# A change to a kernel

A Trainium2 kernel in raw Bass. Each change is traced through the code before it is run; then its result is given, and at the end why.

## The inputs

From the reference program:

~~~python
kernel_name = 'mk_macaron_d1_jaxref_r8_110c62'
~~~

The reference program's inputs, by name, type and shape:

~~~text
L0_attn_hidden_states: float32 [1, 2048, 128]
L0_attn_Wq: float32 [128, 128]
L0_attn_Wk: float32 [128, 128]
L0_attn_Wv: float32 [128, 128]
L0_attn_Wg: float32 [128, 128]
L0_attn_Wo: float32 [128, 128]
L0_attn_sk_w1: float32 [128, 16]
L0_attn_sk_w2: float32 [16, 256]
L0_attn_sk_b2: float32 [256]
L0_attn_sv_w1: float32 [128, 16]
L0_attn_sv_w2: float32 [16, 256]
L0_attn_sv_b2: float32 [256]
L0_attn_gnorm_w: float32 [32]
L0_ffn_shared_gate: float32 [256, 128]
L0_ffn_shared_up: float32 [256, 128]
L0_ffn_shared_down: float32 [128, 256]
L0_ffn_gate_w: float32 [8, 128, 256]
L0_ffn_up_w: float32 [8, 128, 256]
L0_ffn_down_w: float32 [8, 256, 128]
L0_ffn_router_w: float32 [8, 128]
L0_ffn_routing_bias: float32 [8]
~~~

## The kernel

This version passes the check below. Parts that the changes do not touch are left out, as marked.

~~~python
from contextlib import ExitStack
import numpy as np
import concourse.bass as bass
from concourse import mybir
ALU = mybir.AluOpType
ACT = mybir.ActivationFunctionType
F32 = mybir.dt.float32
F16 = mybir.dt.float16
BF16 = mybir.dt.bfloat16
U32 = mybir.dt.uint32
AX_X = mybir.AxisListType.X
P = 128
T = 2048
D = 128
NC = T // P
GT = 4
NG = NC // GT
GW = GT * P
ER = 8
E = ER + 1
I = 256
IH = I // P
EW = 3 * I
H = 4
DK = D // H
M = 64
LOW = 16
HM = H * M
EPS = 1e-5
CLAMP = 32.0
XS = 64.0
WS = 64.0
HS = 16.0
WF = 3
SPF = NG * E
C_ID = 0
C_TRI = C_ID + P
C_REST = C_TRI + P
C_HEAD = C_REST + P
C_PAIR = C_HEAD + H
C_IOTA = C_PAIR + 2
C_COS = C_IOTA + ER
C_SIN = C_COS + NC * DK // 2
C_END = C_SIN + NC * DK // 2
# ... lines 45 to 60 left out
def macaron_kernel(nc, x_in, consts, w_ffn, w_router, router_bias, w_qkvg, w_low, w_slots, w_out, gnorm, out):
    x_d = x_in.rearrange("(g c p) d -> g p c d", p=P, c=GT)
    out_d = out.rearrange("(g c p) d -> g p c d", p=P, c=GT)
    with ExitStack() as ctx:
        def sb(name, shape, dt=F32):
            return ctx.enter_context(nc.sbuf_tensor(name, shape, dt))
        def sem(name):
            return ctx.enter_context(nc.semaphore(name))
        x = sb("x", [P, NC, D])
        cst = sb("cst", [P, C_END])
# ... lines 71 to 81 left out
        wqkvg_hi = sb("wqkvg_hi", [P, 4 * D], F16)
        wqkvg_lo = sb("wqkvg_lo", [P, 4 * D], F16)
        wlow_hi = sb("wlow_hi", [P, 2 * LOW], F16)
        wlow_lo = sb("wlow_lo", [P, 2 * LOW], F16)
        wslots_hi = sb("wslots_hi", [P, 2 * HM], F16)
        wslots_lo = sb("wslots_lo", [P, 2 * HM], F16)
        tri16 = sb("tri16", [P, P], BF16)
        rest16 = sb("rest16", [P, P], BF16)
        head16 = sb("head16", [P, H, P], F16)
        ident16 = sb("ident16", [P, P], F16)
        zero16 = sb("zero16", [P, 512], F16)
        wslots = sb("wslots", [P, 2 * HM])
        wo = sb("wo", [P, D])
        gn = sb("gn", [P, D])
        stats = sb("stats", [P, NG, GT, 6])
        mv = sb("mv", [P, NG, GT, 2])
        rstd = sb("rstd", [P, NG, GT])
        shift = sb("shift", [P, NG, GT])
        xn = sb("xn", [P, 2, GT, D])
        xt_hi = sb("xt_hi", [P, T], F16)
# ... lines 102 to 119 left out
        slots = sb("slots", [P, 2, 2 * HM])
        rope_c = sb("rope_c", [P, 2 * D])
        rope_s = sb("rope_s", [P, 2 * D])
        slot_b1 = sb("slot_b1", [P, 2, 2 * HM], BF16)
        slot_r = sb("slot_r", [P, 2 * HM])
        slot_b2 = sb("slot_b2", [P, 2, 2 * HM], BF16)
        slot_b3 = sb("slot_b3", [P, 2, 2 * HM], BF16)
        qk = sb("qk", [P, 2, 2 * D])
        qk_hi = sb("qk_hi", [P, 2 * D], F16)
        qk_lo = sb("qk_lo", [P, 2 * D], F16)
        qk_t = sb("qk_t", [P, 2, 4, P], F16)
        q_t = sb("q_t", [P, 2, P])
        q_heads = sb("q_heads", [P, 2, 2, H, P], F16)
        v_all = sb("v_all", [P, NC, D])
        gate_raw = sb("gate_raw", [P, NC, D])
        gates = sb("gates", [P, NC, D])
        state = sb("state", [P, 2, HM + 2 * 2 * DK])
        s_masked = sb("s_masked", [P, 2, H, P])
        slot_inv = sb("slot_inv", [P, 2, 2 * HM])
        slot_ln = sb("slot_ln", [P, 2 * HM])
        slot_i0 = sb("slot_i0", [P, 2 * HM])
        slot_zi = sb("slot_zi", [P, 2 * HM])
        logit = sb("logit", [P, HM])
        logit_min = sb("logit_min", [P, H])
        logit_c = sb("logit_c", [P, HM])
        prob = sb("prob", [P, HM])
        prob_sum = sb("prob_sum", [P, H])
        prob_inv = sb("prob_inv", [P, 2, H])
        pz = sb("pz", [P, HM])
        p_heads = sb("p_heads", [P, 2, 2, 2, P])
        vslot_t = sb("vslot_t", [P, 2, 2, P])
        a_masked = sb("a_masked", [P, H, P])
        o1 = sb("o1", [P, D])
        o_sq = sb("o_sq", [P, D])
        o_ss = sb("o_ss", [P, H])
        o_var = sb("o_var", [P, H])
        o_rstd = sb("o_rstd", [P, H])
        var_e = sb("var_e", [P, NC])
        power = sb("power", [P, NC])
# ... lines 159 to 161 left out
        bank = [ctx.enter_context(nc.psum_tensor(f"bank{b}", [P, 512], F32)) for b in range(8)]
# ... lines 163 to 165 left out
        state_ps, sum_ps, qk_ps, slots_ps, s_ps, c_ps, vturn_ps, oturn_ps = bank
        q_t_ps = qk_ps[:, 0:P]
        qk_t_ps = qk_ps[:, P:3 * P].bitcast(F16)
        logit_ps, o_ps = s_ps[:, 0:HM], c_ps[:, 0:P]
        vslot_t_ps, pz_t_ps = vturn_ps[:, 0:HM], vturn_ps[:, HM:2 * HM]
# ... lines 171 to 180 left out
        stats_done, mv_done, rstd_done, xn_done = sem("stats_done"), sem("mv_done"), sem("rstd_done"), sem("xn_done")
        xt_turned, xt_hi_done, xt_lo_done = sem("xt_turned"), sem("xt_hi_done"), sem("xt_lo_done")
        router_done, z_done, score_done, route_step = sem("router_done"), sem("z_done"), sem("score_done"), sem("route_step")
        gate_done, up_done, silu_done, hmul_done = sem("gate_done"), sem("up_done"), sem("silu_done"), sem("hmul_done")
        hhi_done, hlo_done, down_done, added = sem("hhi_done"), sem("hlo_done"), sem("down_done"), sem("added")
        ones_set, shared_set, power_set = sem("ones_set"), sem("shared_set"), sem("power_set")
        attn_split, consts_cast = sem("attn_split"), sem("consts_cast")
        names = ("low_turned low_hi_done low_lo_done v_projected v_copied g_projected gate_silu gate_ready "
                 "projected slots_done clip_done slots_exp slots_b1 slots_rest slots_b2 slots_b3 rope_parts qk_done "
                 "qk_hi_done qk_lo_done qk_turned qk_t_copied q_t_copied q_spread "
                 "s_done vslot_turned vslot_copied sums_done s_mask_done state_copied logits_done sums_ln sums_guess "
                 "sums_prod sums_inv back_done state_zero "
                 "logit_scaled min_done centred prob_done prob_summed pz_done pinv_done pz_turned p_spread "
                 "a_done a_mask_done o_done o1_done sq_done ss_done o_var_done orstd_done o2_done o3_done o_turned o_copied y_done y_added")
        S = {n: sem(n) for n in names.split()}
        block = ctx.enter_context(nc.Block())
        @block.sync
        def _(sp):
            sp.dma_start(x[:, 0:GT, :], x_d[0]).then_inc(x_loaded[0], 16)
            sp.dma_start(cst[:, :], consts).then_inc(consts_loaded, 16)
            sp.dma_start(wr[:, :], w_router).then_inc(router_loaded, 16)
            sp.dma_start(rbias[:, :], router_bias).then_inc(router_loaded, 16)
# ... lines 203 to 213 left out
        def _(act):
# ... lines 215 to 217 left out
            def tokens(f):
                for g in range(NG):
                    act.wait_ge(shift_done, NG * f + g + 1)
                    if NG * f + g >= 2:
                        act.wait_ge(xt_turned, NG * f + g - 1)
                    for c in range(GT):
                        i = act.activation(xn[:, g % 2, c, :], x[:, g * GT + c, :], ACT.Identity,
                                           bias=shift[:, g, c:c + 1], scale=rstd[:, g, c:c + 1])
                    i.then_inc(xn_done, 1)
                    act.wait_ge(xt_turned, NG * f + g + 1)
                    if f == 1 and g == 0:
                        act.wait_ge(up_done, IH * SPF)
                    if f == 2 and g == 0:
                        act.wait_ge(S["slots_done"], NC)
                    act.activation(xt_hi[:, g * GW:(g + 1) * GW], xt_ps[g % 2][:, :], ACT.Copy,
                                   scale=XS).then_inc(xt_hi_done, 1)
            def step(f, e, g, first):
                s = SPF * f + NG * e + g
                for ih in range(IH):
# ... lines 237 to 240 left out
                    act.activation(gate_s[:, ih, :], gate_ps[ih][:, :], ACT.Silu,
                                   scale=1.0 / (XS * WS)).then_inc(silu_done, 1)
                    act.wait_ge(hmul_done, u + 1)
                    if not (f == 0 and first):
                        act.wait_ge(down_done, 2 * (s - NG) + 2)
                    act.activation(h_hi[:, g, ih, :], h32[:, ih, :], ACT.Copy).then_inc(hhi_done, 1)
            def ffn(f):
                act.wait_ge(z_done, f + 1)
                act.activation(score[:, :, :], score_z[:, :, :], ACT.Sigmoid).then_inc(score_done, 1)
                for g in range(NG):
                    step(f, 0, g, True)
                with act.Fori(1, E) as e:
                    for g in range(NG):
                        step(f, e, g, False)
            def prepare(g):
                act.wait_ge(S["low_turned"], g + 1)
                if g == 0:
                    act.wait_ge(ones_set, 3)
                act.activation(low_hi[0:2 * LOW, g * GW:(g + 1) * GW], low_ps[g % 2], ACT.Copy,
                               scale=1.0 / (XS * WS)).then_inc(S["low_hi_done"], 1)
                act.wait_ge(S["v_projected"], g + 1)
                act.activation(v_all[:, g * GT:(g + 1) * GT, :], v_ps[g % 2][:, :].rearrange("p (c d) -> p c d", d=D), ACT.Copy,
                               scale=1.0 / (XS * WS)).then_inc(S["v_copied"], 1)
                act.wait_ge(S["g_projected"], g + 1)
                act.activation(gate_raw[:, g * GT:(g + 1) * GT, :], g_ps[g % 2][:, :].rearrange("p (c d) -> p c d", d=D), ACT.Silu,
                               scale=1.0 / (XS * WS)).then_inc(S["gate_silu"], 1)
            def front_a(c, p, n):
                act.wait_ge(S["clip_done"], c + 1)
                if n >= 2:
                    act.wait_ge(S["back_done"], c - 1)
                act.activation(slots[:, p, :], clipped[:, p, :], ACT.Exp, scale=1.0 / WS).then_inc(S["slots_exp"], 1)
                act.activation(slot_b1[:, p, :], clipped[:, p, :], ACT.Exp, scale=1.0 / WS).then_inc(S["slots_b1"], 1)
            def front_b(c, p, n):
                act.wait_ge(S["slots_rest"], c + 1)
                act.activation(slot_b2[:, p, :], slot_r[:, :], ACT.Copy).then_inc(S["slots_b2"], 1)
            def front_c(c, p, n):
                act.wait_ge(S["qk_done"], c + 1)
                if n >= 1:
                    act.wait_ge(S["qk_turned"], c)
                act.activation(qk_hi[:, :], qk[:, p, :], ACT.Copy).then_inc(S["qk_hi_done"], 1)
            def front_e(c, p, n):
                act.wait_ge(S["qk_turned"], c + 1)
                if n >= 2:
                    act.wait_ge(S["logits_done"], c - 1)
                    act.wait_ge(S["q_spread"], c - 1)
                act.activation(qk_t[:, p, :, :], qk_t_ps.rearrange("p (a t) -> p a t", a=4), ACT.Copy).then_inc(S["qk_t_copied"], 1)
                act.activation(q_t[:, p, :], q_t_ps, ACT.Copy).then_inc(S["q_t_copied"], 1)
            def mid_d(c, p, n):
                act.wait_ge(S["sums_done"], c + 1)
                if n >= 1:
                    act.wait_ge(S["sums_inv"], c)
                act.activation(slot_ln[:, :], sum_ps[:, :], ACT.Ln).then_inc(S["sums_ln"], 1)
            def mid_e(c, p, n):
                act.wait_ge(S["sums_ln"], c + 1)
                act.activation(slot_i0[:, :], slot_ln[:, :], ACT.Exp, scale=-1.0).then_inc(S["sums_guess"], 1)
            def mid_a(c, p, n):
                act.wait_ge(S["vslot_turned"], c + 1)
                if n >= 2:
                    act.wait_ge(S["a_done"], c - 1)
                act.activation(vslot_t[:, p, :, :], vslot_t_ps.rearrange("p (a b) -> p a b", a=2), ACT.Copy).then_inc(S["vslot_copied"], 1)
            def mid_b(c, p, n):
                if n >= 1:
                    act.wait_ge(S["back_done"], c)
                    if n >= 2:
                        act.wait_ge(S["o_done"], c - 1)
                    act.activation(state[:, p, :], state_ps[:, 0:HM + 4 * DK], ACT.Copy).then_inc(S["state_copied"], 1)
            def mid_c(c, p, n):
                act.wait_ge(S["centred"], c + 1)
                if n >= 1:
                    act.wait_ge(S["pz_done"], c)
                act.activation(prob[:, :], logit_c[:, :], ACT.Exp, scale=-DK ** -0.5).then_inc(S["prob_done"], 1)
            def last_a(c, p, n):
                act.wait_ge(S["o_turned"], c + 1)
                if n >= 1:
                    act.wait_ge(S["y_done"], c)
                act.activation(o_t[:, :], o_t_ps, ACT.Copy).then_inc(S["o_copied"], 1)
            def attn_step(i, n):
                front, mid, last, end = stages(i, n)
                if mid:
                    mid_b(*mid)
                if end:
# ... lines 322 to 329 left out
                    mid_a(*mid)
                if front:
                    front_a(*front)
                if front:
                    front_b(*front)
                if mid:
                    mid_c(*mid)
                if front:
                    front_e(*front)
            tokens(0)
            ffn(0)
            tokens(1)
            for g in range(NG):
                prepare(g)
            act.preload_act_table_set("natural_log_exp_and_others")
            attention(act, attn_step)
            tokens(2)
            ffn(1)
        @block.gpsimd
        def _(pool):
            nc.gpsimd.memset(power[:, :], -0.5).then_inc(power_set, 1)
            nc.gpsimd.memset(low_hi[:, :], 0.0).then_inc(power_set, 1)
            nc.gpsimd.memset(low_lo[:, :], 0.0).then_inc(power_set, 1)
            nc.gpsimd.memset(zero16[:, :], 0.0).then_inc(power_set, 1)
            pool.wait_ge(power_set, 4)
            def root(dst, src, n):
                if n:
                    pool.wait_ge(rstd_done, n)
                nc.gpsimd.tensor_scalar(var_e[:, 0:dst.shape[1]], src, EPS, None, ALU.add).then_inc(var_done, 1)
                pool.wait_ge(var_done, n + 1)
                nc.gpsimd.tensor_tensor(dst, var_e[:, 0:dst.shape[1]], power[:, 0:dst.shape[1]], ALU.pow).then_inc(rstd_done, 1)
            def tokens(f):
                for g in range(NG):
                    pool.wait_ge(mv_done, NG * f + g + 1)
                    if f and g == 0:
                        pool.wait_ge(xn_done, NG * f)
                    root(rstd[:, g, :], mv[:, g, :, 1], NG * f + g)
            tokens(0)
            pool.wait_ge(router_loaded, 32)
            nc.gpsimd.tensor_scalar(wrs[:, :], wr[:, :], WS, None, ALU.mult).then_inc(wscaled, 1)
            pool.wait_ge(wscaled, 1)
            nc.gpsimd.tensor_copy(wr_hi[:, :], wrs[:, :]).then_inc(whi_done, 1)
            pool.wait_ge(whi_done, 1)
            nc.gpsimd.tensor_tensor(wr_lo[:, :], wrs[:, :], wr_hi[:, :], ALU.subtract).then_inc(wr_split, 1)
            for e in range(E):
                pool.wait_ge(experts_loaded[e], 16)
                if e:
                    pool.wait_ge(wlo_done, e)
                nc.gpsimd.tensor_scalar(wsc[:, :], wf[:, e % WF, :], WS, None, ALU.mult).then_inc(wscaled, 1)
                pool.wait_ge(wscaled, e + 2)
                nc.gpsimd.tensor_copy(w_hi[:, e, :], wsc[:, :]).then_inc(whi_done, 1)
                pool.wait_ge(whi_done, e + 2)
                nc.gpsimd.tensor_tensor(w_lo[:, e, :], wsc[:, :], w_hi[:, e, :], ALU.subtract).then_inc(wlo_done, 1)
            def o_root(c, p, n):
                pool.wait_ge(S["o_var_done"], c + 1)
                if n >= 1:
                    pool.wait_ge(S["o3_done"], c)
                nc.gpsimd.tensor_tensor(o_rstd[:, :], o_var[:, :], power[:, 0:H], ALU.pow).then_inc(S["orstd_done"], 1)
            def split(hi, lo, src, scaled, n):
                pool.wait_ge(wlo_done, n)
                nc.gpsimd.tensor_scalar(scaled, src, WS, None, ALU.mult).then_inc(wscaled, 1)
                pool.wait_ge(wscaled, n + 2)
                nc.gpsimd.tensor_copy(hi, scaled).then_inc(whi_done, 1)
                pool.wait_ge(whi_done, n + 2)
                nc.gpsimd.tensor_tensor(lo, scaled, hi, ALU.subtract).then_inc(wlo_done, 1)
            pool.wait_ge(attn_loaded, 80)
            split(wlow_hi[:, :], wlow_lo[:, :], wlow[:, :], wsc[:, 0:2 * LOW], E)
            split(wqkvg_hi[:, :], wqkvg_lo[:, :], wqkvg[:, :], wsc[:, 0:4 * D], E + 1)
            split(wslots_hi[:, :], wslots_lo[:, :], wslots[:, :], wsc[:, 0:2 * HM], E + 2)
            def slot_rests(c, p, n):
                pool.wait_ge(S["slots_b1"], c + 1)
                pool.wait_ge(S["slots_exp"], c + 1)
                if n >= 1:
                    pool.wait_ge(S["slots_b3"], c)
                nc.gpsimd.tensor_tensor(slot_r[:, :], slots[:, p, :], slot_b1[:, p, :], ALU.subtract).then_inc(S["slots_rest"], 1)
                pool.wait_ge(S["slots_b2"], c + 1)
                nc.gpsimd.tensor_tensor(slot_b3[:, p, :], slot_r[:, :], slot_b2[:, p, :], ALU.subtract).then_inc(S["slots_b3"], 1)
            def o_gated(c, p, n):
                pool.wait_ge(S["o1_done"], c + 1)
                if n >= 1:
                    pool.wait_ge(S["o3_done"], c)
                nc.gpsimd.tensor_tensor(o2[:, :], o1[:, :], gates[:, c, :], ALU.mult).then_inc(S["o2_done"], 1)
            def attn_step(i, n):
                front, mid, last, end = stages(i, n)
# ... lines 414 to 420 left out
            for g in range(NG):
                pool.wait_ge(S["gate_silu"], g + 1)
                for c in range(g * GT, (g + 1) * GT):
                    i = nc.gpsimd.tensor_tensor(gates[:, c, :], gate_raw[:, c, :], gn[:, :], ALU.mult)
                i.then_inc(S["gate_ready"], 1)
            pool.wait_ge(S["gate_ready"], NG)
            attention(pool, attn_step)
            tokens(2)
        @block.vector
        def _(dve):
            nc.vector.memset(wts[:, :, 0:1], 0.5 / (WS * HS)).then_inc(shared_set, 1)
            dve.wait_ge(consts_loaded, 16)
            nc.vector.tensor_copy(tri16[:, :], tri).then_inc(ones_set, 1)
            nc.vector.tensor_copy(rest16[:, :], rest)
            nc.vector.tensor_copy(ident16[:, :], ident)
            nc.vector.tensor_copy(head16[:, :, :], cst[:, C_HEAD:C_HEAD + H].unsqueeze(2).broadcast_to([P, H, P])).then_inc(ones_set, 1)
            dve.wait_ge(power_set, 4)
            nc.vector.memset(low_hi[2 * LOW:2 * LOW + 1, :], 1.0).then_inc(ones_set, 1)
            def moments(f, g):
                m = NG * f + g
                if f == 0:
                    dve.wait_ge(x_loaded[g], 16)
                elif g == 0:
                    dve.wait_ge(*((added, 2 * SPF) if f == 1 else (S["y_added"], NC)))
                for c in range(GT):
                    i = nc.vector.bn_stats(stats[:, g, c, :], x[:, g * GT + c, :])
                i.then_inc(stats_done, 1)
                dve.wait_ge(stats_done, m + 1)
                for c in range(GT):
                    i = nc.vector.bn_aggr(mv[:, g, c, :], stats[:, g, c, :])
                i.then_inc(mv_done, 1)
            def centre(f, g):
                dve.wait_ge(rstd_done, NG * f + g + 1)
                if f:
                    dve.wait_ge(xn_done, NG * f)
                nc.vector.scalar_tensor_tensor(shift[:, g, :], mv[:, g, :, 0], -1.0, rstd[:, g, :], ALU.mult,
                                               ALU.mult).then_inc(shift_done, 1)
            def low_part(f, g):
                dve.wait_ge(xt_hi_done, NG * f + g + 1)
                nc.vector.scalar_tensor_tensor(xt_lo[:, g * GW:(g + 1) * GW], xt_ps[g % 2][:, :], XS,
                                               xt_hi[:, g * GW:(g + 1) * GW], ALU.mult,
                                               ALU.subtract).then_inc(xt_lo_done, 1)
            def tokens(f):
                moments(f, 0)
                for g in range(NG):
                    if g + 1 < NG:
                        moments(f, g + 1)
                    centre(f, g)
                    if g:
                        low_part(f, g - 1)
                low_part(f, NG - 1)
            routed = [0]
            def chain(ins):
                routed[0] += 1
                ins.then_inc(route_step, 1)
                dve.wait_ge(route_step, routed[0])
            def route(f):
                dve.wait_ge(router_done, f + 1)
                dve.wait_ge(router_loaded, 32)
                nc.vector.scalar_tensor_tensor(score_z[:, :, :], router_ps.rearrange("p (c e) -> p c e", e=ER),
                                               1.0 / (XS * WS), rbias[:, :].unsqueeze(1).broadcast_to([P, NC, ER]), ALU.mult,
                                               ALU.add).then_inc(z_done, 1)
                dve.wait_ge(score_done, f + 1)
                for c in range(NC):
                    i = nc.vector.max(top[:, c, :], score[:, c, :])
                chain(i)
                for c in range(NC):
                    i = nc.vector.max_index(top_at[:, c, :], top[:, c, :], score[:, c, :])
                chain(i)
                nc.vector.tensor_copy(top_af[:, :, :], top_at[:, :, 0:2])
                chain(nc.vector.tensor_tensor(top_sum[:, :], top[:, :, 0], top[:, :, 1], ALU.add))
                chain(nc.vector.reciprocal(top_inv[:, :], top_sum[:, :]))
                chain(nc.vector.scalar_tensor_tensor(share[:, :, :], top[:, :, 0:2], 0.5 / (WS * HS),
                                                     top_inv[:, :].unsqueeze(2).broadcast_to([P, NC, 2]), ALU.mult, ALU.mult))
                for k in range(2):
                    i = nc.vector.tensor_tensor(pick[:, k, :, :], cst[:, C_IOTA:C_IOTA + ER].unsqueeze(1).broadcast_to([P, NC, ER]),
                                                top_af[:, :, k:k + 1].broadcast_to([P, NC, ER]), ALU.is_equal)
                chain(i)
                for k in range(2):
                    i = nc.vector.tensor_tensor(pick[:, k, :, :], pick[:, k, :, :],
                                                share[:, :, k:k + 1].broadcast_to([P, NC, ER]), ALU.mult)
                chain(i)
                chain(nc.vector.tensor_tensor(wts[:, :, 1:E], pick[:, 0, :, :], pick[:, 1, :, :], ALU.add))
# ... lines 504 to 512 left out
            def hidden(f, u, ih, first):
                dve.wait_ge(silu_done, u + 1)
                dve.wait_ge(up_done, u + 1)
                if not first:
                    dve.wait_ge(hlo_done, u - 1)
                nc.vector.scalar_tensor_tensor(h32[:, ih, :], up_ps[ih][:, :], HS / (XS * WS), gate_s[:, ih, :],
                                               ALU.mult, ALU.mult).then_inc(hmul_done, 1)
            def rest_of(u, g, ih):
                dve.wait_ge(hhi_done, u + 1)
                nc.vector.tensor_tensor(h_lo[:, g, ih, :], h32[:, ih, :], h_hi[:, g, ih, :],
                                        ALU.subtract).then_inc(hlo_done, 1)
# ... lines 524 to 531 left out
            def ffn(f):
                for g in range(NG):
                    step(f, 0, g, None)
                with dve.Fori(1, E) as e:
                    for g in range(NG):
                        step(f, e, g, e - 1)
                rest_of(IH * SPF * (f + 1) - 1, NG - 1, 1)
                for g in (NG - 2, NG - 1):
                    for j in range(2):
                        add_half(f, E - 1, g, j)
            def prepare(g):
                dve.wait_ge(S["low_hi_done"], g + 1)
                nc.vector.scalar_tensor_tensor(low_lo[0:2 * LOW, g * GW:(g + 1) * GW], low_ps[g % 2], 1.0 / (XS * WS),
                                               low_hi[0:2 * LOW, g * GW:(g + 1) * GW], ALU.mult,
                                               ALU.subtract).then_inc(S["low_lo_done"], 1)
# ... lines 547 to 567 left out
            def qk_rest(c, p, n):
                dve.wait_ge(S["qk_hi_done"], c + 1)
                dve.wait_ge(S["qk_done"], c + 1)
                nc.vector.tensor_tensor(qk_lo[:, :], qk[:, p, :], qk_hi[:, :], ALU.subtract).then_inc(S["qk_lo_done"], 1)
            def clip(c, p, n):
                dve.wait_ge(S["slots_done"], c + 1)
                if n >= 2:
                    dve.wait_ge(S["slots_b1"], c - 1)
                nc.vector.tensor_scalar(clipped[:, p, :], slots_ps[:, :], CLAMP * WS, -CLAMP * WS, ALU.min,
                                        ALU.max).then_inc(S["clip_done"], 1)
            def spread_q(c, p, n):
                dve.wait_ge(S["qk_t_copied"], c + 1)
                if n >= 2:
                    dve.wait_ge(S["s_done"], c - 1)
                nc.vector.tensor_tensor(q_heads[:, p, :, :, :], qk_t[:, p, 0:2, :].unsqueeze(2).broadcast_to([P, 2, H, P]),
                                        head16[:, :, :].unsqueeze(1).broadcast_to([P, 2, H, P]),
                                        ALU.mult).then_inc(S["q_spread"], 1)
            def mask_s(c, p, n):
                dve.wait_ge(S["s_done"], c + 1)
                if n >= 2:
                    dve.wait_ge(S["logits_done"], c - 1)
                nc.vector.tensor_tensor(s_masked[:, p, :, :], s_ps[:, :].rearrange("p (h t) -> p h t", h=H),
                                        tri.unsqueeze(1).broadcast_to([P, H, P]), ALU.mult).then_inc(S["s_mask_done"], 1)
            def invert(c, p, n):
                dve.wait_ge(S["sums_guess"], c + 1)
                if n >= 1:
                    dve.wait_ge(S["sums_inv"], c)
                nc.vector.tensor_tensor(slot_zi[:, :], sum_ps[:, :], slot_i0[:, :], ALU.mult).then_inc(S["sums_prod"], 1)
                dve.wait_ge(S["sums_prod"], c + 1)
                nc.vector.scalar_tensor_tensor(slot_inv[:, p, :], slot_zi[:, :], 2.0, slot_i0[:, :], ALU.subtract,
                                               ALU.mult).then_inc(S["sums_inv"], 1)
            def soft_a(c, p, n):
                dve.wait_ge(S["logits_done"], c + 1)
                dve.wait_ge(S["sums_inv"], c + 1)
                nc.vector.tensor_tensor(logit[:, :], logit_ps, slot_inv[:, p, 0:HM], ALU.mult).then_inc(S["logit_scaled"], 1)
                dve.wait_ge(S["logit_scaled"], c + 1)
                lv = logit[:, :].rearrange("p (h m) -> p h m", h=H)
                nc.vector.tensor_reduce(logit_min[:, :], lv, AX_X, ALU.min).then_inc(S["min_done"], 1)
                dve.wait_ge(S["min_done"], c + 1)
                if n >= 1:
                    dve.wait_ge(S["prob_done"], c)
                nc.vector.tensor_tensor(logit_c[:, :].rearrange("p (h m) -> p h m", h=H), lv,
                                        logit_min[:, :].unsqueeze(2).broadcast_to([P, H, M]), ALU.subtract).then_inc(S["centred"], 1)
            def soft_b(c, p, n):
                dve.wait_ge(S["prob_done"], c + 1)
                nc.vector.reduce_sum(prob_sum[:, :], prob[:, :].rearrange("p (h m) -> p h m", h=H), AX_X).then_inc(S["prob_summed"], 1)
                if n >= 1:
                    dve.wait_ge(S["pz_turned"], c)
                nc.vector.tensor_tensor(pz[:, :], prob[:, :], slot_inv[:, p, HM:2 * HM], ALU.mult).then_inc(S["pz_done"], 1)
                dve.wait_ge(S["prob_summed"], c + 1)
                nc.vector.reciprocal(prob_inv[:, p, :], prob_sum[:, :]).then_inc(S["pinv_done"], 1)
            def spread_p(c, p, n):
                dve.wait_ge(S["pz_turned"], c + 1)
                if n >= 2:
                    dve.wait_ge(S["o_done"], c - 1)
                for a in range(2):
                    i = nc.vector.tensor_tensor(p_heads[:, p, a, :, :], pz_t_ps[:, a * P:(a + 1) * P].unsqueeze(1).broadcast_to([P, 2, P]),
                                                cst[:, C_PAIR:C_PAIR + 2].unsqueeze(2).broadcast_to([P, 2, P]), ALU.mult)
                i.then_inc(S["p_spread"], 1)
            def mask_a(c, p, n):
                dve.wait_ge(S["a_done"], c + 1)
                if n >= 1:
                    dve.wait_ge(S["o_done"], c)
                nc.vector.tensor_tensor(a_masked[:, :, :], c_ps[:, :].rearrange("p (h t) -> p h t", h=H),
                                        tri.unsqueeze(1).broadcast_to([P, H, P]), ALU.mult).then_inc(S["a_mask_done"], 1)
            def norm_a(c, p, n):
                dve.wait_ge(S["o_done"], c + 1)
                dve.wait_ge(S["pinv_done"], c + 1)
                if n >= 1:
                    dve.wait_ge(S["o2_done"], c)
                nc.vector.tensor_tensor(o1[:, :].rearrange("p (h d) -> p h d", h=H), o_ps.rearrange("p (h d) -> p h d", h=H),
                                        prob_inv[:, p, :].unsqueeze(2).broadcast_to([P, H, DK]), ALU.mult).then_inc(S["o1_done"], 1)
                dve.wait_ge(S["o1_done"], c + 1)
                nc.vector.tensor_tensor(o_sq[:, :], o1[:, :], o1[:, :], ALU.mult).then_inc(S["sq_done"], 1)
                dve.wait_ge(S["sq_done"], c + 1)
                nc.vector.reduce_sum(o_ss[:, :], o_sq[:, :].rearrange("p (h d) -> p h d", h=H), AX_X).then_inc(S["ss_done"], 1)
                dve.wait_ge(S["ss_done"], c + 1)
                if n >= 1:
                    dve.wait_ge(S["orstd_done"], c)
                nc.vector.tensor_scalar(o_var[:, :], o_ss[:, :], DK * EPS, None, ALU.add).then_inc(S["o_var_done"], 1)
            def norm_b(c, p, n):
                dve.wait_ge(S["orstd_done"], c + 1)
# ... lines 650 to 652 left out
                nc.vector.scalar_tensor_tensor(o3[:, :].rearrange("p (h d) -> p h d", h=H), o2[:, :].rearrange("p (h d) -> p h d", h=H),
                                               DK ** 0.5, o_rstd[:, :].unsqueeze(2).broadcast_to([P, H, DK]), ALU.mult,
                                               ALU.mult).then_inc(S["o3_done"], 1)
            def add_y(c, p, n):
                dve.wait_ge(S["y_done"], c + 1)
                nc.vector.tensor_tensor(x[:, c, :], y_ps, x[:, c, :], ALU.add).then_inc(S["y_added"], 1)
            def attn_step(i, n):
# ... lines 660 to 675 left out
                    add_y(*end)
                if mid:
                    soft_a(*mid)
                if mid:
                    soft_b(*mid)
                if front:
                    spread_q(*front)
                if last:
                    norm_a(*last)
                if mid:
                    spread_p(*mid)
            tokens(0)
            route(0)
            ffn(0)
            tokens(1)
            for g in range(NG):
                prepare(g)
            attention(dve, attn_step)
            tokens(2)
            route(1)
            ffn(1)
        @block.tensor
        def _(pe):
            mm = nc.tensor.matmul
            def tokens(f):
                for g in range(NG):
                    n = NG * f + g
                    pe.wait_ge(xn_done, n + 1)
                    if f == 2 and g == 0:
                        pe.wait_ge(S["y_added"], NC)
                    if g >= 2:
                        pe.wait_ge(xt_lo_done, n - 1)
                    for c in range(GT):
                        i = nc.tensor.transpose(xt_ps[g % 2][:, c * P:(c + 1) * P], xn[:, g % 2, c, :], ident)
                    i.then_inc(xt_turned, 1)
            def router(f):
                pe.wait_ge(wr_split, 1)
                pe.wait_ge(xt_lo_done, NG * (2 * f + 1))
                for c in range(NC):
                    ts = slice(c * P, (c + 1) * P)
                    dst = router_ps[:, c * ER:(c + 1) * ER]
                    mm(dst, xt_hi[:, ts], wr_hi[:, :], start=True, stop=False)
                    mm(dst, xt_hi[:, ts], wr_lo[:, :], start=False, stop=False)
                    i = mm(dst, xt_lo[:, ts], wr_hi[:, :], start=False, stop=True)
                i.then_inc(router_done, 1)
            def wcols(parts, e, at, n):
                return parts[:, e, at:at + n]
# ... lines 723 to 746 left out
            def ffn(f):
                pe.wait_ge(wlo_done, 1)
                for g in range(NG):
                    unit(f, 0, g, 0, g == 0)
                    if g >= 2:
                        down_half(f, 0, g - 2, 1)
                    unit(f, 0, g, 1, g == 0)
                    if g >= 1:
                        down_half(f, 0, g - 1, 0)
                with pe.Fori(1, E) as e:
                    if f == 0:
                        pe.wait_ge(wlo_done, e + 1)
                    for g in range(NG):
                        unit(f, e, g, 0, False)
                        down_half(f, e if g >= 2 else e - 1, (g - 2) % NG, 1)
                        unit(f, e, g, 1, False)
                        down_half(f, e if g >= 1 else e - 1, (g - 1) % NG, 0)
                down_half(f, E - 1, NG - 2, 1)
                for j in range(2):
                    down_half(f, E - 1, NG - 1, j)
            def three(dst, a, b, signal):
                mm(dst, a[0], b[0], start=True, stop=False)
                mm(dst, a[0], b[1], start=False, stop=False)
                mm(dst, a[1], b[0], start=False, stop=True).then_inc(signal, 1)
            def prepare(g):
                ts = slice(g * GW, (g + 1) * GW)
                if g == 0:
                    pe.wait_ge(wlo_done, E + 2)
                    pe.wait_ge(added, 2 * SPF)
                if g >= 2:
                    pe.wait_ge(S["low_lo_done"], g - 1)
                three(low_ps[g % 2], (wlow_hi[:, :], wlow_lo[:, :]), (xt_hi[:, ts], xt_lo[:, ts]), S["low_turned"])
                for ps, at, done, read in ((v_ps[g % 2], 2 * D, "v_projected", "v_copied"), (g_ps[g % 2], 3 * D, "g_projected", "gate_silu")):
                    if g >= 2:
                        pe.wait_ge(S[read], g - 1)
                    for c in range(GT):
                        ts = slice((g * GT + c) * P, (g * GT + c + 1) * P)
                        dst, ws = ps[:, c * D:(c + 1) * D], slice(at, at + D)
                        mm(dst, xt_hi[:, ts], wqkvg_hi[:, ws], start=True, stop=False)
                        mm(dst, xt_hi[:, ts], wqkvg_lo[:, ws], start=False, stop=False)
                        i = mm(dst, xt_lo[:, ts], wqkvg_hi[:, ws], start=False, stop=True)
                    i.then_inc(S[done], 1)
            def project(c, p, n):
                if n >= 1:
                    pe.wait_ge(S["q_t_copied"], c)
                else:
                    pe.wait_ge(S["v_copied"], NG)
                three(qk_ps[:, 0:2 * D], (xt_hi[:, bass.ds(c * P, P)], xt_lo[:, bass.ds(c * P, P)]),
                      (wqkvg_hi[:, 0:2 * D], wqkvg_lo[:, 0:2 * D]), S["projected"])
            def slot_logits(c, p, n):
                if n >= 1:
                    pe.wait_ge(S["clip_done"], c)
                else:
                    pe.wait_ge(wlo_done, E + 3)
                    pe.wait_ge(S["low_lo_done"], NG)
                three(slots_ps[:, :], (low_hi[:, bass.ds(c * P, P)], low_lo[:, bass.ds(c * P, P)]),
                      (wslots_hi[:, :], wslots_lo[:, :]), S["slots_done"])
            def turn_qk(c, p, n):
                pe.wait_ge(S["qk_lo_done"], c + 1)
                nc.tensor.transpose(q_t_ps, qk[:, p, 0:D], ident)
                for a, part in enumerate((qk_hi[:, 0:D], qk_lo[:, 0:D], qk_hi[:, D:2 * D], qk_lo[:, D:2 * D])):
                    i = nc.tensor.transpose(qk_t_ps[:, a * P:(a + 1) * P], part, ident16[:, :])
                i.then_inc(S["qk_turned"], 1)
            def scores(c, p, n):
                pe.wait_ge(S["q_spread"], c + 1)
                if n >= 1:
                    pe.wait_ge(S["logit_scaled"], c)
                else:
                    pe.wait_ge(S["gate_silu"], NG)
                three(s_ps[:, :], (qk_t[:, p, 2, :], qk_t[:, p, 3, :]), (q_heads[:, p, 0, :, :], q_heads[:, p, 1, :, :]), S["s_done"])
            def turn_v(c, p, n):
                pe.wait_ge(S["slots_exp"], c + 1)
                if n >= 1:
                    pe.wait_ge(S["p_spread"], c)
                for a in range(2):
                    i = nc.tensor.transpose(vslot_t_ps[:, a * P:(a + 1) * P], slots[:, p, HM + a * P:HM + (a + 1) * P], ident)
                i.then_inc(S["vslot_turned"], 1)
            def running(c, p, n):
                pe.wait_ge(S["slots_b3"], c + 1)
                if n == 0:
                    pe.wait_ge(S["low_lo_done"], NG)
                for k, part in enumerate((slot_b1, slot_b2, slot_b3)):
                    i = mm(sum_ps[:, :], tri16[:, :], part[:, p, :], start=(n == 0 and k == 0), stop=True, skip_group_check=True)
                i.then_inc(S["sums_done"], 1)
            def logits(c, p, n):
                pe.wait_ge(S["s_mask_done"], c + 1)
                if n >= 1:
                    pe.wait_ge(S["state_copied"], c)
                if n >= 1:
                    mm(logit_ps, q_t[:, p, :], state[:, p, 0:HM], start=True, stop=False, skip_group_check=True)
                for h in range(H):
                    hs = slice(h * M, (h + 1) * M)
                    i = mm(logit_ps[:, hs], s_masked[:, p, h, :], slots[:, p, hs], start=(n == 0), stop=True, skip_group_check=True)
                i.then_inc(S["logits_done"], 1)
            def add_state(c, p, n):
                pe.wait_ge(S["sums_prod"], c + 1)
                for part in (slot_b1, slot_b2, slot_b3):
                    mm(sum_ps[:, :], rest16[:, :], part[:, p, :], start=False, stop=True, skip_group_check=True)
                if n >= 1:
                    pe.wait_ge(S["state_copied"], c)
                for h in range(H):
                    mm(state_ps[h * DK:(h + 1) * DK, h * M:(h + 1) * M], qk[:, p, D + h * DK:D + (h + 1) * DK],
                       slots[:, p, h * M:(h + 1) * M], start=False, stop=True, skip_group_check=True)
                for a in range(2):
                    i = mm(state_ps[:, HM + a * 2 * DK:HM + (a + 1) * 2 * DK], slots[:, p, HM + a * P:HM + (a + 1) * P],
                           v_all[:, c, a * 2 * DK:(a + 1) * 2 * DK], start=False, stop=True, skip_group_check=True)
                i.then_inc(S["back_done"], 1)
            def turn_p(c, p, n):
                pe.wait_ge(S["pz_done"], c + 1)
                pe.wait_ge(S["vslot_copied"], c + 1)
                for a in range(2):
                    i = nc.tensor.transpose(pz_t_ps[:, a * P:(a + 1) * P], pz[:, a * P:(a + 1) * P], ident)
                i.then_inc(S["pz_turned"], 1)
            def weights_a(c, p, n):
                pe.wait_ge(S["p_spread"], c + 1)
                pe.wait_ge(S["vslot_copied"], c + 1)
                if n >= 1:
                    pe.wait_ge(S["o1_done"], c)
                for a in range(2):
                    i = mm(c_ps[:, a * 2 * P:(a + 1) * 2 * P], vslot_t[:, p, a, :], p_heads[:, p, a, :, :], start=True, stop=True)
                i.then_inc(S["a_done"], 1)
            def outputs(c, p, n):
                pe.wait_ge(S["a_mask_done"], c + 1)
                for h in range(H):
                    hs = slice(h * DK, (h + 1) * DK)
                    if n >= 1:
                        mm(o_ps[:, hs], p_heads[:, p, h // 2, h % 2, :], state[:, p, HM + h * DK:HM + (h + 1) * DK],
                           start=True, stop=False)
                    i = mm(o_ps[:, hs], a_masked[:, h, :], v_all[:, c, hs], start=(n == 0), stop=True)
                i.then_inc(S["o_done"], 1)
            def turn_o(c, p, n):
                pe.wait_ge(S["o3_done"], c + 1)
                if n >= 1:
                    pe.wait_ge(S["y_added"], c)
                nc.tensor.transpose(o_t_ps, o3[:, :], ident).then_inc(S["o_turned"], 1)
            def out_proj(c, p, n):
                pe.wait_ge(S["o_copied"], c + 1)
                mm(y_ps, o_t[:, :], wo[:, :], start=True, stop=True).then_inc(S["y_done"], 1)
            def attn_step(i, n):
                front, mid, last, end = stages(i, n)
# ... lines 887 to 900 left out
                if mid:
                    logits(*mid)
                if end:
                    out_proj(*end)
                if front:
                    turn_qk(*front)
                if last:
                    outputs(*last)
                if mid:
                    turn_p(*mid)
                if mid:
                    add_state(*mid)
            pe.wait_ge(consts_loaded, 16)
            tokens(0)
            router(0)
            ffn(0)
            tokens(1)
            pe.wait_ge(xt_lo_done, 2 * NG)
            for g in range(NG):
                prepare(g)
            pe.wait_ge(S["low_lo_done"], NG)
            mm(state_ps[:, 0:HM + 4 * DK], zero16[:, 0:P], zero16[:, 0:HM + 4 * DK], start=True, stop=True, skip_group_check=True)
            attention(pe, attn_step)
            tokens(2)
            router(1)
            ffn(1)
def stages(i, n):
    return [(i - late, (n - late) % 2, n - late) if 0 <= n - late < NC else None
            for late in range(4)]
def attention(eng, step):
    for i in range(4):
        step(i, i)
    with eng.Fori(2, NC // 2) as k:
        step(2 * k, 4)
        step(2 * k + 1, 5)
    for i in range(NC, NC + 3):
        step(i, i)
def kernel(**inputs):
# ... lines 939 to 947 left out
    slots = _np.zeros((P, 2 * HM), _np.float32)
# ... lines 949 to 952 left out
    arrays = {
# ... lines 954 to 962 left out
        "gnorm": _np.broadcast_to(_np.tile(a["attn_gnorm_w"], H), (P, D)),
# ... lines 964 to 966 left out
    args = [nc.dram_tensor(k, v.shape, _mybir.dt.from_np(v.dtype), kind="ExternalInput").ap() for k, v in arrays.items()]
    args.append(nc.dram_tensor("out_dram", (T, D), _mybir.dt.float32, kind="ExternalOutput").ap())
# ... lines 969 to 972 left out
~~~

## The check

Each version is built for the chip and then run in the instruction-level simulator with its race detector on. The run must end, and the outputs must be finite and agree with the reference within bounds. A version can fail by a data race, a semaphore race, a deadlock, NaN or inf, wrong values, a read of memory that it has not written, or a refusal by the build. The simulator fills memory that was never written with NaN and refuses most reads of bytes that still belong to an earlier tile.

## Change 1, to the kernel above

~~~diff
--- before.py
+++ after.py
@@ -88,8 +88,8 @@
         tri16 = sb("tri16", [P, P], BF16)
         rest16 = sb("rest16", [P, P], BF16)
         head16 = sb("head16", [P, H, P], F16)
+        zero16 = sb("zero16", [P, HM + 4 * DK], F16)
         ident16 = sb("ident16", [P, P], F16)
-        zero16 = sb("zero16", [P, 512], F16)
         wslots = sb("wslots", [P, 2 * HM])
         wo = sb("wo", [P, D])
         gn = sb("gn", [P, D])
@@ -129,7 +129,6 @@
         qk_lo = sb("qk_lo", [P, 2 * D], F16)
         qk_t = sb("qk_t", [P, 2, 4, P], F16)
         q_t = sb("q_t", [P, 2, P])
-        q_heads = sb("q_heads", [P, 2, 2, H, P], F16)
         v_all = sb("v_all", [P, NC, D])
         gate_raw = sb("gate_raw", [P, NC, D])
         gates = sb("gates", [P, NC, D])
@@ -146,7 +145,8 @@
         prob_sum = sb("prob_sum", [P, H])
         prob_inv = sb("prob_inv", [P, 2, H])
         pz = sb("pz", [P, HM])
-        p_heads = sb("p_heads", [P, 2, 2, 2, P])
+        q_heads = sb("q_heads", [P, 2, 2, H, P], F16)
+        p_t = sb("p_t", [P, 2, 2, P])
         vslot_t = sb("vslot_t", [P, 2, 2, P])
         a_masked = sb("a_masked", [P, H, P])
         o1 = sb("o1", [P, D])
@@ -187,10 +187,10 @@
         attn_split, consts_cast = sem("attn_split"), sem("consts_cast")
         names = ("low_turned low_hi_done low_lo_done v_projected v_copied g_projected gate_silu gate_ready "
                  "projected slots_done clip_done slots_exp slots_b1 slots_rest slots_b2 slots_b3 rope_parts qk_done "
-                 "qk_hi_done qk_lo_done qk_turned qk_t_copied q_t_copied q_spread "
+                 "qk_hi_done qk_lo_done qk_turned qk_t_copied q_t_copied q_spread a_even "
                  "s_done vslot_turned vslot_copied sums_done s_mask_done state_copied logits_done sums_ln sums_guess "
                  "sums_prod sums_inv back_done state_zero "
-                 "logit_scaled min_done centred prob_done prob_summed pz_done pinv_done pz_turned p_spread "
+                 "logit_scaled min_done centred prob_done prob_summed pz_done pinv_done pz_turned p_copied "
                  "a_done a_mask_done o_done o1_done sq_done ss_done o_var_done orstd_done o2_done o3_done o_turned o_copied y_done y_added")
         S = {n: sem(n) for n in names.split()}
         block = ctx.enter_context(nc.Block())
@@ -303,12 +303,25 @@
                     act.wait_ge(S["back_done"], c)
                     if n >= 2:
                         act.wait_ge(S["o_done"], c - 1)
-                    act.activation(state[:, p, :], state_ps[:, 0:HM + 4 * DK], ACT.Copy).then_inc(S["state_copied"], 1)
+                    for h in range(H):
+                        rows, cols = slice(h * DK, (h + 1) * DK), slice(h * M, (h + 1) * M)
+                        act.activation(state[rows, p, cols], state_ps[rows, cols], ACT.Copy)
+                    for j in range(2):
+                        rows = slice(j * M, (j + 1) * M)
+                        i = act.activation(state[rows, p, HM:].rearrange("p (a b d) -> p a b d", a=2, d=DK)[:, :, j, :],
+                                           state_ps[rows, HM:HM + 4 * DK].rearrange("p (a b d) -> p a b d", a=2, d=DK)[:, :, j, :],
+                                           ACT.Copy)
+                    i.then_inc(S["state_copied"], 1)
             def mid_c(c, p, n):
                 act.wait_ge(S["centred"], c + 1)
                 if n >= 1:
                     act.wait_ge(S["pz_done"], c)
                 act.activation(prob[:, :], logit_c[:, :], ACT.Exp, scale=-DK ** -0.5).then_inc(S["prob_done"], 1)
+            def mid_f(c, p, n):
+                act.wait_ge(S["pz_turned"], c + 1)
+                if n >= 2:
+                    act.wait_ge(S["o_done"], c - 1)
+                act.activation(p_t[:, p, :, :], pz_t_ps.rearrange("p (a b) -> p a b", a=2), ACT.Copy, scale=-1.0).then_inc(S["p_copied"], 1)
             def last_a(c, p, n):
                 act.wait_ge(S["o_turned"], c + 1)
                 if n >= 1:
@@ -336,6 +349,8 @@
                     mid_c(*mid)
                 if front:
                     front_e(*front)
+                if mid:
+                    mid_f(*mid)
             tokens(0)
             ffn(0)
             tokens(1)
@@ -350,8 +365,9 @@
             nc.gpsimd.memset(power[:, :], -0.5).then_inc(power_set, 1)
             nc.gpsimd.memset(low_hi[:, :], 0.0).then_inc(power_set, 1)
             nc.gpsimd.memset(low_lo[:, :], 0.0).then_inc(power_set, 1)
+            nc.gpsimd.memset(state[:, :, :], 0.0).then_inc(power_set, 1)
             nc.gpsimd.memset(zero16[:, :], 0.0).then_inc(power_set, 1)
-            pool.wait_ge(power_set, 4)
+            pool.wait_ge(power_set, 5)
             def root(dst, src, n):
                 if n:
                     pool.wait_ge(rstd_done, n)
@@ -434,7 +450,7 @@
             nc.vector.tensor_copy(rest16[:, :], rest)
             nc.vector.tensor_copy(ident16[:, :], ident)
             nc.vector.tensor_copy(head16[:, :, :], cst[:, C_HEAD:C_HEAD + H].unsqueeze(2).broadcast_to([P, H, P])).then_inc(ones_set, 1)
-            dve.wait_ge(power_set, 4)
+            dve.wait_ge(power_set, 5)
             nc.vector.memset(low_hi[2 * LOW:2 * LOW + 1, :], 1.0).then_inc(ones_set, 1)
             def moments(f, g):
                 m = NG * f + g
@@ -616,14 +632,6 @@
                 nc.vector.tensor_tensor(pz[:, :], prob[:, :], slot_inv[:, p, HM:2 * HM], ALU.mult).then_inc(S["pz_done"], 1)
                 dve.wait_ge(S["prob_summed"], c + 1)
                 nc.vector.reciprocal(prob_inv[:, p, :], prob_sum[:, :]).then_inc(S["pinv_done"], 1)
-            def spread_p(c, p, n):
-                dve.wait_ge(S["pz_turned"], c + 1)
-                if n >= 2:
-                    dve.wait_ge(S["o_done"], c - 1)
-                for a in range(2):
-                    i = nc.vector.tensor_tensor(p_heads[:, p, a, :, :], pz_t_ps[:, a * P:(a + 1) * P].unsqueeze(1).broadcast_to([P, 2, P]),
-                                                cst[:, C_PAIR:C_PAIR + 2].unsqueeze(2).broadcast_to([P, 2, P]), ALU.mult)
-                i.then_inc(S["p_spread"], 1)
             def mask_a(c, p, n):
                 dve.wait_ge(S["a_done"], c + 1)
                 if n >= 1:
@@ -682,8 +690,6 @@
                     spread_q(*front)
                 if last:
                     norm_a(*last)
-                if mid:
-                    spread_p(*mid)
             tokens(0)
             route(0)
             ffn(0)
@@ -817,7 +823,7 @@
             def turn_v(c, p, n):
                 pe.wait_ge(S["slots_exp"], c + 1)
                 if n >= 1:
-                    pe.wait_ge(S["p_spread"], c)
+                    pe.wait_ge(S["p_copied"], c)
                 for a in range(2):
                     i = nc.tensor.transpose(vslot_t_ps[:, a * P:(a + 1) * P], slots[:, p, HM + a * P:HM + (a + 1) * P], ident)
                 i.then_inc(S["vslot_turned"], 1)
@@ -844,9 +850,7 @@
                     mm(sum_ps[:, :], rest16[:, :], part[:, p, :], start=False, stop=True, skip_group_check=True)
                 if n >= 1:
                     pe.wait_ge(S["state_copied"], c)
-                for h in range(H):
-                    mm(state_ps[h * DK:(h + 1) * DK, h * M:(h + 1) * M], qk[:, p, D + h * DK:D + (h + 1) * DK],
-                       slots[:, p, h * M:(h + 1) * M], start=False, stop=True, skip_group_check=True)
+                mm(state_ps[:, 0:HM], qk[:, p, D:2 * D], slots[:, p, 0:HM], start=False, stop=True, skip_group_check=True)
                 for a in range(2):
                     i = mm(state_ps[:, HM + a * 2 * DK:HM + (a + 1) * 2 * DK], slots[:, p, HM + a * P:HM + (a + 1) * P],
                            v_all[:, c, a * 2 * DK:(a + 1) * 2 * DK], start=False, stop=True, skip_group_check=True)
@@ -858,21 +862,26 @@
                     i = nc.tensor.transpose(pz_t_ps[:, a * P:(a + 1) * P], pz[:, a * P:(a + 1) * P], ident)
                 i.then_inc(S["pz_turned"], 1)
             def weights_a(c, p, n):
-                pe.wait_ge(S["p_spread"], c + 1)
+                pe.wait_ge(S["p_copied"], c + 1)
                 pe.wait_ge(S["vslot_copied"], c + 1)
                 if n >= 1:
                     pe.wait_ge(S["o1_done"], c)
-                for a in range(2):
-                    i = mm(c_ps[:, a * 2 * P:(a + 1) * 2 * P], vslot_t[:, p, a, :], p_heads[:, p, a, :, :], start=True, stop=True)
-                i.then_inc(S["a_done"], 1)
+                for j, done in enumerate(("a_even", "a_done")):
+                    rows = slice(j * M, (j + 1) * M)
+                    for a in range(2):
+                        i = mm(c_ps[:, (2 * a + j) * P:(2 * a + j + 1) * P], vslot_t[rows, p, a, :], p_t[rows, p, a, :], start=True, stop=True)
+                    i.then_inc(S[done], 1)
+                    if j == 0:
+                        pe.wait_ge(S["a_even"], c + 1)
             def outputs(c, p, n):
                 pe.wait_ge(S["a_mask_done"], c + 1)
                 for h in range(H):
                     hs = slice(h * DK, (h + 1) * DK)
-                    if n >= 1:
-                        mm(o_ps[:, hs], p_heads[:, p, h // 2, h % 2, :], state[:, p, HM + h * DK:HM + (h + 1) * DK],
-                           start=True, stop=False)
-                    i = mm(o_ps[:, hs], a_masked[:, h, :], v_all[:, c, hs], start=(n == 0), stop=True)
+                    if n >= 1 and h % 2 == 0:
+                        pair = slice(h * DK, (h + 2) * DK)
+                        mm(o_ps[:, pair], p_t[:, p, h // 2, :], state[:, p, HM + h * DK:HM + (h + 2) * DK],
+                           start=True, stop=True, skip_group_check=True)
+                    i = mm(o_ps[:, hs], a_masked[:, h, :], v_all[:, c, hs], start=(n == 0), stop=True, skip_group_check=True)
                 i.then_inc(S["o_done"], 1)
             def turn_o(c, p, n):
                 pe.wait_ge(S["o3_done"], c + 1)
@@ -907,9 +916,9 @@
                 if last:
                     outputs(*last)
                 if mid:
+                    add_state(*mid)
+                if mid:
                     turn_p(*mid)
-                if mid:
-                    add_state(*mid)
             pe.wait_ge(consts_loaded, 16)
             tokens(0)
             router(0)
@@ -918,8 +927,7 @@
             pe.wait_ge(xt_lo_done, 2 * NG)
             for g in range(NG):
                 prepare(g)
-            pe.wait_ge(S["low_lo_done"], NG)
-            mm(state_ps[:, 0:HM + 4 * DK], zero16[:, 0:P], zero16[:, 0:HM + 4 * DK], start=True, stop=True, skip_group_check=True)
+            mm(state_ps[:, 0:HM + 4 * DK], zero16[:, 0:P], zero16[:, :], start=True, stop=True, skip_group_check=True)
             attention(pe, attn_step)
             tokens(2)
             router(1)
~~~

### Trace

1. The diff, in order.
- `zero16` moves and shrinks from 512 to HM + 4·DK = 384 columns. `q_heads` moves. `p_heads` [P,2,2,2,P] becomes `p_t` [P,2,2,P].
- Semaphore `a_even` is added and `p_spread` becomes `p_copied`.
- ACT `mid_b`: one copy of `state` becomes four blocks of 32 rows and two of 64 rows. New `mid_f` copies `pz_t_ps` into `p_t` with scale -1, at the end of the ACT step.
- Pool adds a memset of `state`. `power_set` waits go from 4 to 5 on Pool and DVE.
- DVE loses `spread_p`.
- PE `turn_v` waits on `p_copied`. `add_state` uses one 128-row product in place of four head products. `weights_a` uses 64-row operands. `outputs` uses paired products. `turn_p` and `add_state` swap.
- PE loses `pe.wait_ge(S["low_lo_done"], NG)` before the matmul that zeroes `state_ps` (bank 0).

2. Buffers. `zero16[:, :]` is [128, 384] and the output is `state_ps[:, 0:HM + 4 * DK]`, also 384 columns, so the shapes agree. `p_t` takes 2048 bytes per partition against 4096 for `p_heads`; SBUF use falls. No printed line still names `p_heads` or `p_spread`.

3. Does the memset of `state` precede its users? Pool raises `power_set` to 5, DVE waits for 5 and then does the third `ones_set` increment, and ACT waits `ones_set` 3 in `prepare(0)`. ACT first writes `state` in `mid_b` at n = 1. PE reads `state` only after `state_copied`. The chain closes it. The same chain covers `zero16`: PE's `prepare(2)` still waits `low_lo_done` 1, and DVE produces that after `power_set` 5.

4. Does the diagonal copy give the right numbers? The single product fills all 128×256 of the key state, cross-head blocks included. `mid_b` copies rows 32h..32h+31, columns 64h..64h+63, and the rest of `state` stays zero from the memset. For the value part, rows 64j..64j+63 take the 32 columns of head 2a+j. For a = 1, j = 1 that is columns 256+96..256+127, which is head 3. Row starts 0, 32, 64 and 96 match on both sides. Right.

5. Is scale -1 right? `invert` computes (zi − 2)·i0, which is −1/sum to first order, so `slot_inv` is negative. That matches `ALU.min` and the negative Exp scale in the logits. `pz = prob * slot_inv` is therefore negative and `mid_f` turns it positive. The old sign came from `C_PAIR`, whose values are set in lines left out; the printed signs make −1 there the consistent reading.

6. `outputs` at n ≥ 1: h = 0 writes columns 0..63 with `start=True`, then h = 0 and h = 1 add with `start=False`. h = 2 starts on columns 64..127 and clears the bank's written-bits, but columns 0..63 have had their last addition by then. The bits for 64..127 are set again before h = 2 and h = 3 add. At n = 0 each head starts alone. The zero off-blocks in `state` keep the pair separate.

7. `weights_a`: rows 0..63 and 64..127 are different row tiles writing one bank, `c_ps`. The Trainium skill's tensor-tiling and PSUM pages state that different row tiles may not access one bank at the same time. For c = 0, both j = 0 products are issued, the second raises `a_even` to 1, and PE waits for 1 before j = 1. TensorE matmuls complete in program order, so that increment covers both products. The wait keeps the row tiles apart. `a_even` has one incrementer and rises by one per chunk.

8. `p_t` reuse: `mid_f` at chunk c overwrites the slot of c−2 after `o_done` ≥ c−1, which covers `outputs(c−2)` and, before it, `weights_a(c−2)`. `turn_v(c)` waits `p_copied` ≥ c before rewriting bank 6, so `mid_f(c−1)` has read it. `turn_p` still waits `vslot_copied`. Covered.

9. Does the swap or the late `mid_f` make a cycle? `add_state(c)` waits `sums_prod` (DVE `invert`, fed by ACT `mid_e`) and `state_copied` ≥ c; neither needs `turn_p(c)`. `turn_p(c)` needs `pz_done`, which needs `mid_c` on ACT, and that stands before `mid_f`. `front_e` also stands before `mid_f` and needs `turn_qk`, issued earlier on PE. Parts of the `attn_step` bodies are left out; no printed line closes a loop.

10. The removed wait. What used bank 0 before the zeroing matmul, and does anything else order it? The definition of `low_ps` is left out, so its banks must be read from the guards.
- `project` guards first use of bank 2 with `v_copied` NG.
- `scores` guards first use of bank 4 with `gate_silu` NG.
- `running` guards first use of bank 1 (`sum_ps`) with `low_lo_done` NG, and the removed line guarded bank 0 (`state_ps`) with the same semaphore.
- PE waits `xt_lo_done` 2·NG before `prepare`, which suits the `xt_ps` pair.
- Four pairs (low, v, g, xt) fill eight banks, and the guards place low on 0 and 1, v on 2 and 3, g on 4 and 5, xt on 6 and 7. `low_ps[0]` in bank 0 is the consistent reading.

11. With that layout, trace the last trips. `prepare(2)` on PE waits `low_lo_done` ≥ 1 and writes `low_ps[0]`. ACT then reads `low_ps[0]` to make `low_hi` of group 2 (`low_hi_done` 3), and DVE reads `low_ps[0]` to make `low_lo` of group 2 (`low_lo_done` 3). `prepare(3)` on PE waits `low_lo_done` ≥ 2, `v_copied` ≥ 2 and `gate_silu` ≥ 2.
- `low_lo_done` 2 is DVE's group 1.
- `v_copied` 2 and `gate_silu` 2 are ACT's group 1, ahead of `low_hi` for group 2 in ACT's order.
So after `prepare(3)` PE knows nothing of either group 2 read. The next PE instruction is now `mm(state_ps[:, 0:HM + 4 * DK], ...)`, writing all 128 partitions and columns 0..383 of bank 0.

12. Could a later wait rescue it? `slot_logits` at n = 0 waits `low_lo_done` NG and `running` waits it again, but both lie inside `attention`, after the zeroing matmul. `project`'s `v_copied` NG is also later. None protects the zeroing write, whose overlap is with ACT and DVE reads of rows 0..31. If the reads lose, `low_hi` or `low_lo` of group 2 receives zeros; a simultaneous access is also the PSUM bank collision that the skill's PSUM page describes.

13. Weighing. The arithmetic, sign, row-tile order and slot reuse all close. The open place is bank 0: a write on PE with no wait after the group 2 reads on ACT and DVE. It is missing from the order on every schedule, so a race detector is expected to report it before values matter. The uncertainty is the unseen bank list for `low_ps`, which the guards point to strongly. Forecast: a data race on PSUM bank 0 between the zeroing matmul and the reads of `low_ps[0]`.

Verdict before the run: it fails with a data race (chance of passing: 13 in 100).

### Result

The version failed with a data race.

~~~text
PsumBankConflict: PSUM bank conflict (core 0): PE WRITE(bank0) and the earlier Activation READ(bank0) both use PSUM bank 0, partitions 0-31, and nothing orders them: the earlier instruction is Activation instruction #198 and engine PE is only synchronized with Activation instructions through #197.
Prior Instruction I-326 : ACT Activation wait:S[low_turned]>=3 out=[dt.float16@low_hi_set+1024:[[2048, 32], [1, 512]]] in=[dt.float32@bank0_set:[[512, 32], [1, 512]], 0, 0.000244140625, 0] func=ActivationFunctionType.Copy  update:S[low_hi_done]++1
Current Instruction I-3034 :  PE Matmult out=[dt.float32@bank0_set:[[512, 128], [1, 384]]] in=[dt.float16@zero16_set:[[384, 128], [1, 384]], dt.float16@zero16_set:[[384, 128], [1, 128]]] start_tensor_calc=True stop_tensor_calc=True tile_size=(128, 128) tile_position=(0, 0) 
~~~

## Trying a fix

Steps 10 and 11 found this: PE's zeroing matmul I-3034 writes bank 0, partitions 0-31, unordered after ACT's read I-326, whose wait `low_turned` >= 3 marks group 2. PE is synchronized only through ACT #197, one short of #198. Restoring the `low_lo_done` NG wait covers ACT's and DVE's reads.

~~~diff
--- before.py
+++ after.py
@@ -928,4 +928,5 @@
             for g in range(NG):
                 prepare(g)
+            pe.wait_ge(S["low_lo_done"], NG)
             mm(state_ps[:, 0:HM + 4 * DK], zero16[:, 0:P], zero16[:, :], start=True, stop=True, skip_group_check=True)
             attention(pe, attn_step)
~~~

DVE raises `low_lo_done` to NG only after its own group reads and after `low_hi_done` NG, so both engines' reads of bank 0 precede the zeroing write. The passing kernel had the same wait there, so no cycle comes with it. The remaining risk is a fault that the early stop hid: the 64-row tiles in `weights_a`, the blockwise `state` copy, or the `add_state` and `turn_p` swap against left-out lines. Chance of passing: 83 in 100.

The patched version passed the check.

The passing run confirms that one restored wait clears the report, and it shows no second fault in the row tiles, the blockwise copy or the swap; the patched version was not run on a chip. The patch cures the fault. It gives up only the dropped wait, and so any start of the zeroing write before group 3's low part; the rest of the change stays. The wait is one count longer than bank 0 needs: group 2 is the last to use `low_ps[0]`, so `low_lo_done` at NG - 1 would already cover both reads. That smaller wait was not run.

## Why change 1 failed

Rule, from the message: two engines that use one PSUM bank on shared partitions must be ordered. Before the change, `pe.wait_ge(S["low_lo_done"], NG)` protected the zeroing matmul. The DVE read of group 2 was likely exposed too; the message does not name it.

A chip would be harmed if the accesses met: the Trainium skill's PSUM page has a TensorE write and a ScalarE read on one bank and quadrant raise `PSUM_COLLISION` and return wrong data. Not run.

The trace in hindsight. The forecast of the trace was right, and step 11 decided it.

Step 12 is wrong in one detail. A losing ACT read does put zeros in `low_hi`, but `low_lo` is the scaled bank value minus `low_hi`. If only the DVE read loses, `low_lo` becomes the negative of `low_hi`, not zero.

Step 10 rested on an unprinted bank list, inferred from the guards; the message confirms bank 0 for `low_ps[0]`. Step 5's sign in `C_PAIR` rested on left-out lines, and step 9 on the partly left-out `attn_step`. The patched version keeps the new sign, the row-tile wait and the swapped order, so the check accepts them; it settles nothing about the chip.

To carry over. When a change deletes a wait ahead of the first write to a reused PSUM bank, find the bank's last reader on each engine and count whether the remaining waits on the writer's engine reach it, not merely the reader one group earlier.
